# A change to a kernel

A Trainium2 kernel in raw Bass. Each change is traced through the code before it is run; then its result is given, and at the end why.

## The inputs

From the reference program:

~~~python
kernel_name = 'mk_gnn_preln_d2_gnn_r8_5acd78'
~~~

The reference program's inputs, by name, type and shape:

~~~text
x: float32 [12500, 64]
src: int32 [212500]
dst: int32 [212500]
edge_attr_16: float32 [212500, 16]
edge_type_8: int32 [212500]
L0_gnn_edge_matrix: float32 [8, 4096]
L0_gnn_w_ih: float32 [192, 64]
L0_gnn_w_hh: float32 [192, 64]
L0_gnn_b_ih: float32 [192]
L0_gnn_b_hh: float32 [192]
L1_gnn_W_att1: float32 [144, 144]
L1_gnn_b_att1: float32 [144]
L1_gnn_W_att2: float32 [1, 144]
L1_gnn_b_att2: float32 [1]
L1_gnn_W_lin: float32 [64, 64]
L1_gnn_b_lin: float32 [64]
L1_gnn_W_ih: float32 [192, 64]
L1_gnn_b_ih: float32 [192]
L1_gnn_W_hh: float32 [192, 64]
L1_gnn_b_hh: float32 [192]
~~~

## The kernel

This version passes the check below. Parts that the changes do not touch are left out, as marked.

~~~python
import concourse.bass as bass
from concourse import mybir
from contextlib import ExitStack
P = 128
N_NODES = 12500
N_EDGES = 212500
HID = 64
ATTR = 16
TYPES = 8
GATES = 3 * HID
H1 = 2 * HID + ATTR
BANK = 512
N_WIN = -(-N_NODES // P)
NW = 4 * -(-N_WIN // 4)
N_KEYS = NW
LAST_NODES = N_NODES - (N_WIN - 1) * P
COLS = 1664
SLOTS = P * COLS
TILES = SLOTS // P
LAST_COLS = N_EDGES - (P - 1) * COLS
N_PAD = SLOTS - N_EDGES
PAD_KEY = N_WIN * P
GV = 4
NS = 4
BODY = GV * NS
VISITS = BODY * -(-(-(-N_EDGES // P) + N_WIN - 1) // BODY)
LOOPS = VISITS // BODY
CS = 6
C_BODY = GV * CS
C_VISITS = C_BODY * -(-VISITS // C_BODY)
C_LOOPS = C_VISITS // C_BODY
VTAB = max(VISITS, C_VISITS)
VCHUNK = VTAB // 4
HW = N_WIN - 1
ROW_ONE = H1 + HID
ROW_SRC = ROW_ONE + 1
ROW = ROW_SRC + 1
REC0 = 2
REC1 = 3
BLOCKS = COLS // P
IDS = 4
BIG = float(1 << 20)
MASKED = float(1 << 100)
PARTS = 3
PW = PARTS * H1 // 2
EARLY = 8
PAIRS = [(a, w) for a in range(PARTS) for w in range(PARTS)][:-1]
BIAS0 = HID + GATES
BIAS = BIAS0 + HID + GATES + HID
AT_BLOCK = P // ATTR
AT_BLOCKS = TILES // AT_BLOCK
AT_LOOPS = AT_BLOCKS // 2
VGROUPS = VTAB // GV
EPS = 1.0e-5
SORT_COLS = 16
SORT_ROW = ATTR + IDS
KEPT = 128
TILE_GROUPS = TILES // GV
TILE_LOOPS = TILE_GROUPS // NS
COUNT_LOOPS = N_KEYS // NS
STREAMS = 4
HALVES = 2
R_STEP = HALVES * 4 + 1
STREAM_TILES = TILES // (STREAMS * HALVES)
RANK_LOOPS = STREAM_TILES // NS
G_LOOPS = NW // 4
G_PAIRS = 10
PAIR_LOOPS = NW // 2 // G_PAIRS
H_SLOTS = 5
FIRST_W = 20
T_PAIRS = NW // 2
AT_SQRT, AT_FLAG, AT_COUNTS, AT_SORT, AT_TURN, AT_BOUND = 7, 13, 16, 19, (22, 24), (27, 30, 32)
G_GROUP = 5
N_GROUPS = NW // 2 // G_GROUP
G_DEV, G_SQ, G_VAR, G_ROOT, G_SCALE = (G_GROUP + n for n in (1, 2, 3, 4, 6))
G_LAG = 2 * G_GROUP + 3
G_BANK = (2, 3, 7)
G_SLOTS = NW // 2 + G_LAG + 2
G_STORE = G_LAG + 5
RSQRT_BITS = 0x5f3759df
ROWS_A = 16 * ((P - 1) // 16)
class Chain:
    def __init__(self, eng, sem):
        self.eng, self.sem = eng, sem
        self.base = self.k = self.i = self.per = 0
    def body(self, i, per):
        if not self.per:
            self.base += self.k
        self.i, self.per, self.k = i, per, 0
    def end_body(self):
        assert self.k == self.per, (self.k, self.per)
        self.k = 0
    def end_loop(self, n):
        self.base += n * self.per
        self.i = self.per = self.k = 0
    def do(self, ins):
        self.k += 1
        ins.then_inc(self.sem, 1)
        return self.base + self.i * self.per + self.k
    def need(self, mark):
        self.eng.wait_ge(self.sem, mark)
    def link(self, ins):
        self.need(self.do(ins))
def first(i):
    return isinstance(i, int) and i == 0
def build(nc, x, src, dst, attr, etype, edge_matrix, w_ih0, w_hh0, b_ih0, b_hh0,
          w_att1, b_att1, w_att2, b_att2, w_lin, b_lin, w_ih1, b_ih1, w_hh1, b_hh1, out):
    f32, i32, bf16, u16 = mybir.dt.float32, mybir.dt.int32, mybir.dt.bfloat16, mybir.dt.uint16
    ALU = mybir.AluOpType
    ACT = mybir.ActivationFunctionType
    AX = mybir.AxisListType
    ENG = mybir.EngineType
    ds = bass.ds
    ctx = ExitStack()
    def sb(name, shape, dt=f32):
        return ctx.enter_context(nc.sbuf_tensor(name, shape, dt))
    def sem(name):
        return ctx.enter_context(nc.semaphore(name))
    def sems(name, n):
        return [sem(f"{name}{j}") for j in range(n)]
    def dram(name, shape, dt=f32):
        return nc.dram_tensor(name, shape, dt, kind="Internal").ap()
    def regs(engine, tab, v, top, n=GV):
        _, r = nc.values_load_multi_w_load_instructions(
            tab[0:1, ds(v, n)], engines=(engine,), min_val=0, max_val=top,
            skip_runtime_bounds_check_because="the table's entries are bounded when it is made")
        return r
    def per_group(t, a):
        return t.unsqueeze(2).to_broadcast([P, GV, a])
    with ctx:
        table = dram("msg_table", [NW * P * TYPES, HID])
        attr_d = dram("attr_by_dst", [SLOTS, ATTR])
        attrT_d = dram("attr_turned", [TILES * ATTR * len(PAIRS), P], bf16)
        wpair_d = dram("w_attr_parts", [ATTR, len(PAIRS) * H1], bf16)
        p_d = dram("src_part", [P, NW * PW])
        xs_d = dram("x_kept", [P, NW * HID])
        h_d = dram("h_kept", [P, NW * HID])
        h0T_d = dram("h0_turned", [HID, NW * P])
        hT_d = dram("h_turned", [HID, NW * P])
        rows_d = dram("rows_by_src", [SLOTS, ROW])
        sorted_d = dram("edges_by_dst", [SLOTS, SORT_ROW])
        wide = sb("wide", [P, max(NW * (HID + H1), N_WIN * PW)])
        xs = wide[:, 0:NW * HID].rearrange("p (w k) -> p w k", k=HID)
        big = wide[:, NW * HID:NW * (HID + H1)]
        h = sb("h", [P, NW, HID])
        acc_mem = sb("acc", [P, HID + NW * (HID + 1)])
        acc_flat = acc_mem[:, HID:HID + NW * (HID + 1)]
        acc = acc_flat.rearrange("p (w k) -> p w k", k=HID + 1)
        wbase_all = sb("wbase", [P, 1 + VTAB])
        wbase = wbase_all[:, 1:1 + VTAB]
        visits = sb("visits", [P, VTAB], i32)
        wwin, wtile, wslot, woff = (visits[32 * k:32 * k + 1, :] for k in range(4))
        wfirst = sb("wfirst", [1, VGROUPS], i32)
        wgot = sb("wgot", [1, VTAB // BODY], i32)
        kl_all = sb("kl_all", [P, VTAB], bf16)
        RING = 8700
        ring = sb("ring", [P, RING])
        ident = sb("ident", [P, P])
# ... lines 159 to 165 left out
        AT = sb("AT", [P, TYPES * HID])
# ... lines 167 to 172 left out
        wpair = sb("wpair", [P, H1], bf16)
# ... lines 174 to 197 left out
        before = sb("before", [P, 1], i32)
        out_of_order = sb("out_of_order", [P, 1])
        at = [0]
        def part(t, n, limit):
            at[0] += n
            assert at[0] <= limit, at[0]
            return t[:, at[0] - n:at[0]]
# ... lines 205 to 209 left out
        typ_i = planes[2].bitcast(i32)
        win = part(big, COLS // 2, NW * H1).bitcast(bf16)
        swin = part(big, COLS // 2, NW * H1).bitcast(bf16)
        mask = swin
        scan = part(big, COLS, NW * H1)
        A_g = big[:, 0:KEPT * HID].rearrange("p (t k) -> p t k", k=HID)
        idx_all = planes[3].bitcast(i32)
        src_T = scan
        swin_T = part(big, COLS // 2, NW * H1).bitcast(bf16)
        q_tab = big.rearrange("p (w j) -> p w j", j=H1)
        p_tab = wide[:, 0:N_WIN * PW].bitcast(bf16).rearrange("p (w j) -> p w j", j=PARTS * H1)
        iota_v = ring[:, 0:VTAB]
        vmask = ring[:, VTAB:2 * VTAB]
        t0 = 2 * VTAB
        iota_r = ring[:, 5100:5100 + VTAB]
        t_hT = ring[:, t0:t0 + 4 * P].rearrange("p (b s n) -> p b s n", b=2, s=2)
        t_out = ring[:, t0 + 4 * P:t0 + 4 * P + 2 * BANK].rearrange("p (s n) -> p s n", s=2)
        w_rest = ring[0:ATTR, 7000:7000 + H1]
        w_parts = ring[0:ATTR, 7200:7200 + PARTS * H1 // 2].bitcast(bf16).rearrange("k (a n) -> k a n", a=PARTS)
# ... lines 229 to 234 left out
        d_pos = ring[:, 8440:8440 + SORT_COLS].bitcast(i32)
        def groups(t, n, k, limit=RING):
            return part(t, n * GV * k, limit).rearrange("p (s u k) -> p s u k", s=n, u=GV)
        def marks(n=NS):
            return part(ring, n * GV, RING).rearrange("p (s u) -> p s u", s=n)
        def onehots(n=NS):
            return part(ring, n * GV * P // 2, RING).bitcast(bf16).rearrange("p (s u k) -> p s u k", s=n, u=GV)
        h0m = ring[:, 6780:6780 + H_SLOTS * 2 * P].rearrange("p (s u n) -> p s u n", s=H_SLOTS, u=2)
        at[0] = 0
        A_D = groups(ring, NS, P)
# ... lines 245 to 247 left out
        A_H = part(ring, 2 * HALVES * STREAMS * N_KEYS // 2, RING).bitcast(bf16).rearrange("p (b h s w) -> p b h s w", b=2, h=HALVES, s=STREAMS)
# ... lines 249 to 254 left out
        B_D = onehots()
        B_DT = groups(ring, NS, P)
# ... lines 257 to 260 left out
        B_at = onehots()
# ... lines 262 to 264 left out
        C_S = groups(ring, CS, P)
        C_W = groups(ring, 2, HID + 1)
        sel = part(ring, GV * P // 2, RING).bitcast(bf16)
        C_PT = part(ring, P, RING).bitcast(bf16).rearrange("p (s n) -> p s n", s=2)
        C_parts = part(ring, CS * PARTS * GV // 2, RING).bitcast(bf16).rearrange("p (s k) -> p s k", s=CS)
        C_kl = part(ring, CS * GV // 2, RING).bitcast(bf16).rearrange("p (s u) -> p s u", s=CS)
        C_mp = part(ring, CS * GV * PARTS // 2, RING).bitcast(bf16).rearrange("p (s u k) -> p s u k", s=CS, u=GV)
        C_raw, C_s, C_r, C_tm, C_pen, C_mo, C_mr, C_df, C_cr, C_mg, C_z, C_d, C_p = (marks(CS) for _ in range(13))
        C_zero, C_step = part(ring, GV, RING), part(ring, GV, RING)
        C_mn = part(ring, 1 + CS * GV, RING)
        at[0] = 0
        C_V = groups(h[:, :, :].rearrange("p w k -> p (w k)"), CS, ROW, NW * HID)
        spare = acc_flat
        at[0] = 0
        recs1 = part(spare, TILES * 2, NW * HID).rearrange("p (t k) -> p t k", k=2)
        P_hT = [t.rearrange("p (u k) -> p u k", u=2) for t in (AT[:, 0:2 * P], AT[:, 2 * P:4 * P])]
        P_out = seed[:, :, :].rearrange("p j n -> p (j n)")[:, 0:4 * PW].bitcast(bf16).rearrange("p (s u a k) -> p s u a k", s=2, u=2, a=PARTS)
        P_raw = ring[:, 2304:2304 + 4 * H1].rearrange("p (s u k) -> p s u k", s=2, u=2)
        P_rest = ring[:, 8190:8190 + 2 * H1].rearrange("p (u k) -> p u k", u=2)
        G_sq = ring[:, 3072:3072 + 4 * G_GROUP * HID].rearrange("p (b w k) -> p b w k", b=2, k=HID)
        at[0] = 0
        def pairs(n):
            return part(ring, 4 * n, RING).rearrange("p (s u n) -> p s u n", s=2, u=2)
# ... lines 288 to 294 left out
        banks = ctx.enter_context(nc.psum_tensor("banks", [P, 8 * BANK], f32))
        bank = [banks[:, j * BANK:(j + 1) * BANK] for j in range(8)]
        bank_b = [b.bitcast(bf16) for b in bank]
        def four(b, k):
            return b[:, 0:4 * k].rearrange("p (u k) -> p u k", u=4)
        def by_window(j):
            return banks[:, j * BANK:(j + 2) * BANK].rearrange("p (u n) -> p u n", u=2)
        def two(b, k):
            return b[:, 0:2 * k].rearrange("p (u k) -> p u k", u=2)
# ... lines 304 to 307 left out
        r_T, r_c = sem("r_T"), sem("r_c")
# ... lines 309 to 312 left out
        s_var, s_std, s_h, s_sq = sem("s_var"), sem("s_std"), sem("s_h"), sem("s_sq")
# ... lines 314 to 325 left out
        t_T, t_Tc, t_mm, t_cp = (sem(f"t_{k}") for k in ("T", "Tc", "mm", "cp"))
        s_bd, s_bp = sem("s_bd"), sem("s_bp")
        n_in, s_fold, s_dev = sem("g1_in"), sem("s_fold"), sem("s_dev")
# ... lines 329 to 333 left out
            sem(f"c_{k}") for k in ("add", "mn", "N", "kl", "S", "St", "STc", "pre", "sp", "pt", "pc", "MKt", "df", "cr", "mg", "d", "p", "W", "ag", "acc"))
        c_raw, c_s, c_mm = sem("c_raw"), sem("c_s"), sem("c_mm")
        kept = sem("kept")
        c_init, c_new, c_pen = sem("c_init"), sem("c_new"), sem("c_pen")
        g_T, g_Tc, g_mm, g_t, g_v, g_n, g_x = (sem(f"g0_{k}") for k in ("T", "Tc", "mm", "t", "v", "n", "x"))
        n_c = sem("g1_c")
        n_ones, s_final = sem("n_ones"), sem("s_final")
        N_CONST = 8
        N_CONSTB = 11
        N_CINIT = 8
        X_LOADS = [16, 32] + [0] * (CS - 2)
        H0_LOADS = [X_LOADS[j] + (16 * (NW // 2 // H_SLOTS) if j < H_SLOTS else 0) for j in range(CS)]
        C_LOADS = [H0_LOADS[j] + 16 * GV * C_LOOPS for j in range(CS)]
        def turn(eng, name):
            eng.sem_inc(turns[name], 1)
# ... lines 349 to 351 left out
        def weight(pieces, n, outs):
            j = len(turned)
            t = ring[0:n, P * j:P * (j + 1)]
            for w, c in pieces:
                loads.append((t[:, c:c + w.shape[1]], w))
            end = max(c + w.shape[1] for w, c in pieces)
            turned.append((t[:, 0:end], n, end, outs))
            return t
# ... lines 360 to 375 left out
        WCOPIES = sum(len(outs) for _, _, _, outs in turned)
# ... lines 377 to 381 left out
        N_WDMA = len(loads) + len(rows_of) + 3
        N_PADDED = 5
        N_CLEAR = 9
        attrT_t = attrT_d.rearrange("(t k) p -> t k p", k=P)
        rows_t = rows_d.rearrange("(t p) k -> t p k", p=P)
        def tile_of(t, r):
            return t[ds(r, 1), :, :].rearrange("a p k -> (a p) k")
        def run_ticks(eng, tick, depth, ch=None, per=0, ns=NS, loops=LOOPS):
            def body(i, slots, alive):
                for s in slots:
                    tick(i, s, {k: ((s - k) % ns, i if s >= k else i - 1) for k in range(depth) if alive(s, k)})
            def straight(i, slots, alive):
                body(i, slots, alive)
                if ch:
                    ch.base, ch.k = ch.base + ch.k, 0
            straight(0, range(ns), lambda s, k: s >= k)
            straight(1, range(ns), lambda s, k: True)
            if ch:
                ch.base -= 2 * per
            with eng.Fori(2, loops) as i:
                if ch:
                    ch.body(i, per)
                body(i, range(ns), lambda s, k: True)
                if ch:
                    ch.end_body()
            if ch:
                ch.end_loop(loops)
            straight(loops, range(depth - 1), lambda s, k: s < k)
        def written_out(tick, depth, n):
            for k in range(n + depth - 1):
                tick(k, {d: k - d for d in range(depth) if 0 <= k - d < n})
        def loop(eng, n, body, start=0):
            if start == 0:
                body(0)
                start = 1
            with eng.Fori(start, n) as i:
                body(i)
        def after(eng, s, t, j, back=0, slots=NS, incs=1):
            v = j * slots + (t + 1 - back)
            if not (isinstance(v, int) and v < 1):
                eng.wait_ge(s, v * incs)
        def after_c(eng, s, t, j, back=0, incs=1):
            after(eng, s, t, j, back, CS, incs)
        def after_g(eng, s, t, j, back=0, incs=1):
            after(eng, s, t, j, back, G_PAIRS, incs)
        def after2(eng, s, t, j, back=0, incs=1):
            after(eng, s, t, j, back, 2, incs)
        @block.sync
        def _(sp):
            sp.wait_ge(s_padded, N_PADDED)
            whole = (N_WIN - 1) * P
            sp.dma_start(xs[:, 0:FIRST_W, :], x[0:FIRST_W * P, :].rearrange("(w p) f -> p w f", p=P)).then_inc(c_in[0], 16)
            sp.wait_ge(s_padded, N_PADDED + N_CLEAR)
            for r, w in loads:
# ... lines 436 to 440 left out
            sp.dma_start(b2bc[:, :], b_att2.rearrange("(a n) -> a n", a=1).to_broadcast([P, 1])).then_inc(s_w, 16)
            sp.dma_start(xs[:, FIRST_W:N_WIN - 1, :], x[FIRST_W * P:whole, :].rearrange("(w p) f -> p w f", p=P)).then_inc(c_in[1], 16)
            sp.dma_start(xs[0:LAST_NODES, N_WIN - 1, :], x[whole:N_NODES, :]).then_inc(c_in[1], 16)
            sp.dma_start(attr_d[0:N_EDGES, :].rearrange("(a b) k -> a (b k)", a=500),
                         attr.rearrange("(a b) k -> a (b k)", a=500)).then_inc(s_attr, 16)
# ... lines 446 to 449 left out
            def store_table(i):
                for s in range(2):
                    sp.wait_ge(t_Tc, 2 * i + s + 1)
                    sp.dma_start(h0T_d[:, (2 * i + s) * P:(2 * i + s + 1) * P], t_hT[0:HID, i % 2, s, :]).then_inc(t_keep[i % 2], 16)
                for s in range(2):
                    sp.wait_ge(t_cp, 2 * i + s + 1)
                    sp.dma_start(table_w[2 * i + s], t_out[:, s, :]).then_inc(t_st[s], 16)
# ... lines 457 to 460 left out
            with sp.If(flag > 0):
                sp.wait_ge(s_attr, 48)
                attr_p = attr_d.rearrange("(p c) k -> p c k", p=P)
                def load_attr(i):
                    if not first(i):
                        sp.wait_ge(d_free, i)
                    sp.dma_start(d_rows[:, :, 0:ATTR], attr_p[:, ds(i * SORT_COLS, SORT_COLS), :]).then_inc(d_attr, 16)
                loop(sp, COLS // SORT_COLS, load_attr)
                sp.wait_ge(d_sent, 1)
# ... lines 470 to 481 left out
            sp.wait_ge(w_out, 16)
            sp.dma_start(wpair[:, :], wpair_d.rearrange("k (c n) -> (k c) n", n=H1)).then_inc(w_back, 16)
            def load_blocks(i):
                for j in range(2):
                    if not first(i):
                        sp.wait_ge(at_T, i * 2 * PARTS)
                    sp.dma_start(A_at[:, j, :].rearrange("p (t k) -> p t k", k=ATTR),
                                 at_src[ds(i * 2 + j, 1)].rearrange("a p t k -> (a p) t k")).then_inc(at_in[j], 16)
            loop(sp, AT_LOOPS, load_blocks)
            for b in range(2):
# ... lines 492 to 504 left out
                if j >= 0:
                    sp.wait_ge(p_p, j + 1)
                    sp.dma_start(p_d[:, j * 2 * PW:(j + 1) * 2 * PW],
                                 P_out[:, j % 2, :, :, :].rearrange("p u a k -> p (u a k)").bitcast(f32)).then_inc(p_st[j % 2], 16)
            for b in range(2):
                sp.wait_ge(t_keep[b], 16 * (T_PAIRS + G_LOOPS))
            sp.wait_ge(g_x, NW // 2)
            sp.dma_start(xs_d[:, :], wide[:, 0:NW * HID]).then_inc(kept, 16)
            sp.wait_ge(s_h, 2 + N_GROUPS)
            sp.dma_start(h_d[:, :], h[:, :, :].rearrange("p w k -> p (w k)")).then_inc(kept, 16)
            sp.wait_ge(b_pad, 3)
            sp.dma_start(rows_d[N_EDGES:N_EDGES + 3 * P, :].rearrange("(p a) k -> p (a k)", a=3),
                         padrows.rearrange("p a k -> p (a k)")).then_inc(b_padout, 16)
            sp.dma_start(rows_d[N_EDGES + 3 * P:SLOTS, :], padrows[0:N_PAD - 3 * P, 0, :]).then_inc(b_padout, 16)
            for stored in at_st:
                sp.wait_ge(stored, 16 * AT_LOOPS)
            def load_attrT(i):
                for s in range(NS):
                    r = regs(ENG.SP, wfirst, i * NS + s, TILES - GV, 1)
                    if not first(i):
                        sp.wait_ge(b_sc[s], 16 * GV * i)
                    sp.dma_start(B_at[:, s, :, :], attrT_t[ds(r[0], GV), :, :].rearrange("t k p -> k t p")).then_inc(b_in[s], 16)
            for k in range(EARLY):
                loop(sp, 4 * (k + 1), load_attrT, 4 * k)
                if k == 0:
                    sp.wait_ge(kept, 32)
                    for s in range(2):
                        sp.wait_ge(p_st[s], 16 * G_LOOPS)
                c = slice(k * NW * HID // EARLY, (k + 1) * NW * HID // EARLY)
                sp.dma_start(wide[:, c], p_d[:, c]).then_inc(p_back, 16)
            loop(sp, LOOPS, load_attrT, 4 * EARLY)
            sp.wait_ge(b_sent, 1)
            sp.wait_ge(b_padout, 32)
            sp.dma_start(wide[:, NW * HID:N_WIN * PW], p_d[:, NW * HID:N_WIN * PW]).then_inc(p_back, 16)
            sp.wait_ge(s_vtab, 2)
            def load_rows(i):
                for s in range(CS):
                    r = regs(ENG.SP, wtile, i * C_BODY + s * GV, TILES - 1)
                    after_c(sp, c_W, s, i, CS)
                    for u in range(GV):
                        sp.dma_start(C_V[:, s, u, :], tile_of(rows_t, r[u])).then_inc(c_in[s], 16)
            loop(sp, C_LOOPS, load_rows)
            n_w = 2 * G_PAIRS
            def back(c):
                sp.dma_start(hm[0:HID, c * n_w:(c + 1) * n_w, :].rearrange("p w n -> p (w n)"), hT_d[:, c * n_w * P:(c + 1) * n_w * P]).then_inc(c_in[c], 16)
                sp.dma_start(wide[:, c * n_w * HID:(c + 1) * n_w * HID], xs_d[:, c * n_w * HID:(c + 1) * n_w * HID]).then_inc(c_in[c], 16)
            def h_back(c):
                sp.dma_start(h[:, c * n_w:(c + 1) * n_w, :].rearrange("p w k -> p (w k)"), h_d[:, c * n_w * HID:(c + 1) * n_w * HID]).then_inc(c_in[c], 16)
            sp.wait_ge(c_pre, 2 * CS * C_LOOPS)
            back(0)
# ... lines 555 to 562 left out
            for c in range(PAIR_LOOPS):
                sp.wait_ge(g_x, NW // 2 + (c + 1) * G_PAIRS)
                k = slice(c * n_w, min((c + 1) * n_w, N_WIN - 1))
                sp.dma_start(x_out[:, k, :], xs[:, k, :]).then_inc(s_final, 16)
            sp.dma_start(out[whole:N_NODES, :], xs[0:LAST_NODES, N_WIN - 1, :]).then_inc(s_final, 16)
            sp.wait_ge(s_final, 16 * (PAIR_LOOPS + 1))
        @block.gpsimd
# ... lines 570 to 593 left out
                def scatter(i):
                    pool.wait_ge(d_attr, 16 * (i + 1))
                    pool.wait_ge(d_ready, i + 1)
                    turn(pool, "pool")
                    for c in range(SORT_COLS):
                        g.indirect_dma_start(
                            out=sorted_d[:, :], out_offset=bass.IndirectOffsetOnAxis(ap=d_pos[:, c:c + 1], axis=0),
                            in_=d_rows[:, c, :], in_offset=None).then_inc(d_sc, 16)
                    pool.wait_ge(d_sc, 16 * SORT_COLS * (i + 1))
                    pool.sem_inc(d_free, 1)
# ... lines 604 to 636 left out
            def send(i):
                for s in range(NS):
                    after(pool, b_row, s, i, incs=2)
                    after(pool, b_pos, s, i, incs=2)
                    turn(pool, "pool")
                    for u in range(GV):
                        g.indirect_dma_start(
                            out=rows_d[:, :], out_offset=bass.IndirectOffsetOnAxis(ap=B_pos[:, s, u:u + 1], axis=0),
                            in_=B_row[:, s, u, :], in_offset=None, bounds_check=SLOTS - 1, oob_is_err=False).then_inc(b_sc[s], 16)
# ... lines 646 to 707 left out
        def _(act):
# ... lines 709 to 721 left out
            act.wait_ge(s_const, N_CONST)
            def std(k, w):
                act.wait_ge(s_var, k)
                a.activation(small[:, NW + w.start:NW + w.stop], small[:, w], ACT.Sqrt, bias=eps_t[:, :], scale=1.0 / HID).then_inc(s_std, 1)
            def copy_plane(k):
                to = (src_T, idx_all)[k].rearrange("q (p j) -> q j p", j=BLOCKS)
                act.wait_ge(r_T, k + 1)
                for m in range(0, BLOCKS, 4):
                    c = min(4, BLOCKS - m)
                    last = a.copy(to[:, m:m + c, :], four(bank[4 + m // 4], P)[:, 0:c])
                last.then_inc(r_c, 1)
            std(1, slice(0, FIRST_W))
            def table_copies(k, stages):
# ... lines 735 to 752 left out
            for s in range(2):
                act.wait_ge(t_st[s], 16 * T_PAIRS)
            act.wait_ge(r_c, REC0)
            act.wait_ge(r_c, REC0)
            at_dst = attrT_d.rearrange("(b q c) p -> b q c p", q=P, c=len(PAIRS))
            def pick(i, k=None):
                for s in range(NS):
                    if i is not None:
                        if not first(i):
                            act.wait_ge(a_g[s], 16 * GV * i)
                        turn(act, "act")
                        a.copy(A_idx[:, s, :], idx_all[:, ds(i * BODY + s * GV, GV)]).then_inc(a_idx, 1)
                    if k is not None and s < PARTS:
                        for j in range(2):
# ... lines 767 to 780 left out
            T = NW // 2
            for k in range(G_SLOTS):
                if k < T:
                    act.wait_ge(g_T, k + 1)
                    if k >= H_SLOTS:
                        act.wait_ge(g_mm, k - H_SLOTS + 1)
                    a.copy(h0m[HID:P, k % H_SLOTS, :, :], two(bank[k % 2], P)[HID:P]).then_inc(g_Tc, 1)
                if 2 <= k < T + 2:
                    act.wait_ge(g_v, k - 1)
                    a.activation(G_n[:, k % 2, :, :], G_v[:, k % 2, :, :], ACT.Tanh).then_inc(g_n, 1)
                if 1 <= k < T + 1:
                    j = k - 1
                    act.wait_ge(g_mm, j + 1)
                    if j >= 2:
                        act.wait_ge(g_x, j - 1)
                    a.activation(G_t[:, j % 2, :, :], two(bank[G_BANK[j % 3]], 4 * HID)[:, :, HID:GATES], ACT.Tanh, scale=0.5).then_inc(g_t, 1)
                if k == T + 1:
                    act.wait_ge(r_pos, R_STEP * RANK_LOOPS)
                    a.copy(recs1[:, :, 0], src_T).then_inc(r_c, 1)
                    a.copy(recs1[:, :, 1], place_T).then_inc(r_c, 1)
                    act.wait_ge(r_c, 2 * REC0)
                g, step = divmod(k - G_SQ, G_GROUP)
                if 0 <= g < N_GROUPS and step == 0:
                    act.wait_ge(s_dev, g + 1)
                    if g >= 2:
                        act.wait_ge(s_var, 2 + g - 1)
                    a.activation(G_sq[:, g % 2, :, :], h[:, 2 * g * G_GROUP:2 * (g + 1) * G_GROUP, :], ACT.Square).then_inc(s_sq, 1)
                j = k - G_LAG
                if 0 <= j < T:
                    act.wait_ge(p_T, j + 1)
                    if j >= 2:
                        act.wait_ge(p_mm, j - 1)
                        act.wait_ge(t_keep[j % 2], 16 * (T_PAIRS + j // 2))
                    a.copy(P_hT[j % 2][0:HID, :, :], two(bank[4], P)[0:HID]).then_inc(p_Tc, 1)
                j = k - G_LAG - 1
                if 0 <= j < T:
                    act.wait_ge(p_mm, j + 1)
                    if j >= 2:
                        act.wait_ge(p_p, j - 1)
                    a.copy(q_tab[:, 2 * j:2 * j + 2, :], by_window(5)[:, :, H1:2 * H1]).then_inc(p_q, 1)
                    a.copy(P_raw[:, j % 2, :, :], by_window(5)[:, :, 0:H1]).then_inc(p_raw, 1)
            act.wait_ge(b_pad, 3)
            def rows(i, s, stages):
                if 0 in stages:
                    after(act, b_DT, s, i)
                    after(act, b_hr, s, i, NS)
                    a.copy(B_DT[:, s, :, :], four(bank_b[s % 2], P)).then_inc(b_DTc, 1)
                if 1 in stages:
                    t, j = stages[1]
# ... lines 830 to 832 left out
                    for half in range(2):
                        a.copy(B_row[:, t, 2 * half:2 * half + 2, 0:ROW_ONE],
                               two(bank[2 + 2 * (t % 2) + half], ROW_ONE)).then_inc(b_row, 1)
            run_ticks(act, rows, 2)
            act.wait_ge(s_vtab, 2)
# ... lines 838 to 869 left out
            def update1(i, s, stages):
                if 0 in stages:
                    after_g(act, g_T, s, i + PAIR_LOOPS)
                    a.copy(hm[HID:P, ds((i * G_PAIRS + s) * 2, 2), :], two(bank[s % 2], P)[HID:P]).then_inc(g_Tc, 1)
                if 2 in stages:
                    t, j = stages[2]
# ... lines 876 to 884 left out
        def _(pe):
# ... lines 886 to 889 left out
            for j, (t, n, end, _) in enumerate(turned):
                tr(bank[j // 4][0:end, (j % 4) * P:(j % 4) * P + n], t, ident[0:n, 0:n]).then_inc(s_wT, 1)
            pe.wait_ge(s_wcopied, WCOPIES)
            mm(bank[5][:, 0:GATES], raw_lin, whh1T[:, :], start=True, stop=True).then_inc(s_fold, 1)
            pe.wait_ge(s_h, 1)
            def flag_sum():
                pe.wait_ge(s_flagp, 1)
                mm(bank[4][0:1, 3 * P:3 * P + 1], out_of_order[:, :], ones[:, 0:1], start=True, stop=True).then_inc(s_tot, 1)
            def visit_counts(k):
                pe.wait_ge(s_cnt, k + 1)
                mm(bank[4][:, 0:N_KEYS], ones[:, :], cnt[:, :], start=True, stop=True)
                mm(bank[4][:, P:P + N_KEYS], tri[:, :], cnt[:, :], start=True, stop=True)
                mm(bank[4][0:N_KEYS, 2 * P:2 * P + 1], cnt[:, :], ones[:, 0:1], start=True, stop=True).then_inc(s_tot, 1)
            def turn_plane(k):
                pe.wait_ge(s_kA, k + 1)
                if k:
                    pe.wait_ge(r_c, k)
                for j in range(BLOCKS):
                    last = tr(bank[4 + j // 4][:, (j % 4) * P:(j % 4 + 1) * P], planes[k][:, j * P:(j + 1) * P], ident[:, :])
                last.then_inc(r_T, 1)
            def bound(step):
                K = N_KEYS
# ... lines 912 to 948 left out
            def visit_tables(k):
                K = N_KEYS
# ... lines 951 to 967 left out
            for j in range(BLOCKS):
# ... lines 969 to 973 left out
                last.then_inc(s_kl, 1)
            pe.wait_ge(r_c, REC0)
            pe.wait_ge(s_constb, N_CONSTB)
            pe.wait_ge(a_zero, 1)
            def turn_blocks(i, a):
                for j in range(2):
                    if a == 0:
                        pe.wait_ge(at_in[j], 16 * (i + 1))
                    if not (first(i) and a == 0):
                        pe.wait_ge(at_cp, i * 2 * PARTS + 2 * (a - 1) + j + 1)
                    last = mm(bank[6 + j][:, 0:P], A_at[:, j, :], ident[:, :], start=True, stop=a == 0)
                    for b in range(a):
                        last = mm(bank[6 + j][:, 0:P], minus_b[:, :], A_atT[:, j, b, :], start=False, stop=b == a - 1)
                    last.then_inc(at_T, 1)
            def below(k, b):
                for half in range(HALVES):
                    pe.wait_ge(r_H, HALVES * k + half + 1)
                    mm(bank[4 + half][:, 0:STREAMS * N_KEYS], tri_b[:, :], A_H[:, b, half, :, :].rearrange("p s w -> p (s w)"),
                       start=False, stop=False, skip_group_check=True).then_inc(r_mm, 1)
            def rest(i, s):
                for half in range(HALVES):
                    pe.wait_ge(r_pos, R_STEP * (i - COUNT_LOOPS) + HALVES * s + half + 1)
                    mm(bank[4 + half][:, 0:STREAMS * N_KEYS], rest_b[:, :], A_H[:, s % 2, half, :, :].rearrange("p s w -> p (s w)"),
                       start=False, stop=False, skip_group_check=True).then_inc(r_mm, 1)
            def sums0(i, blocks=False, ranks=False):
                got = pe.value_load(wgot[0:1, ds(i, 1)], min_val=16 * GV, max_val=16 * GV * TILE_LOOPS)
                for s in range(NS):
# ... lines 1001 to 1033 left out
            T = NW // 2
            pe.wait_ge(p_ones, 2)
            for k in range(G_SLOTS):
                if k < T:
                    if k >= 2:
                        pe.wait_ge(g_Tc, k - 1)
                    for u in range(2):
                        w = (2 * k + u) * (HID + 1)
                        last = tr(bank[k % 2][:, u * P:(u + 1) * P], acc_mem[:, w:w + 2 * HID], ident[:, :])
                    last.then_inc(g_T, 1)
                j = k - 1
                if 0 <= j < T:
# ... lines 1046 to 1051 left out
                        mm(b, ones_b[:, :], bias3[:, 0:BIAS0], start=True, stop=False)
                        last = mm(b, h0m[:, j % H_SLOTS, u, :], wst0[:, :], start=False, stop=True)
                    last.then_inc(g_mm, 1)
                j = k - G_LAG
                if 0 <= j < T:
                    pe.wait_ge(s_h, 2 + j // G_GROUP + 1)
                    if j >= 1:
                        pe.wait_ge(p_Tc, j)
                    for u in range(2):
                        last = tr(bank[4][0:HID, u * P:(u + 1) * P], h[:, 2 * j + u, :], ident[:, :])
                    last.then_inc(p_T, 1)
                j = k - G_LAG - 1
                if 0 <= j < T:
                    pe.wait_ge(p_Tc, j + 1)
                    if j >= 1:
                        pe.wait_ge(p_raw, j)
                    for u in range(2):
                        last = mm(bank[5 + u][:, 0:2 * H1], P_hT[j % 2][:, u, :], wab[:, :], start=True, stop=True)
                    last.then_inc(p_mm, 1)
# ... lines 1071 to 1073 left out
            def rows(i, s, stages):
# ... lines 1075 to 1080 left out
                if 1 in stages:
                    t, j = stages[1]
                    r = regs(ENG.PE, wwin, j * BODY + t * GV, N_WIN - 1)
                    o = regs(ENG.PE, woff, j * BODY + t * GV, GV - 1)
                    pe.wait_ge(b_in[t], 16 * (j + 1))
                    after(pe, b_DTc, t, j)
                    after(pe, b_row, t, j, 2, incs=2)
                    for u in range(GV):
                        b = bank[2 + 2 * (t % 2) + u // 2][:, (u % 2) * ROW_ONE:(u % 2 + 1) * ROW_ONE]
                        w = ds(r[u], 1)
                        mm(b[:, 0:H1], B_DT[:, t, u, :], q_tab[:, w, :].rearrange("p a k -> p (a k)"), start=True, stop=False)
                        mm(b[:, 0:H1], B_at[:, t, ds(o[u], 1), :].rearrange("p a k -> p (a k)"), wpair[:, :], start=False, stop=True)
                        last = mm(b[:, H1:ROW_ONE], B_DT[:, t, u, :], h[:, w, :].rearrange("p a k -> p (a k)"), start=True, stop=True)
                    last.then_inc(b_hr, 1)
            run_ticks(pe, rows, 2)
            pe.wait_ge(b_row, 2 * NS * LOOPS)
            visit_tables(1)
            pe.wait_ge(s_vtab, 2)
            pe.wait_ge(p_back, 16 * (EARLY + 1))
            pe.wait_ge(c_init, N_CINIT)
            def tick(i, s, stages):
                if 1 in stages:
# ... lines 1103 to 1137 left out
                if 2 in stages:
# ... lines 1139 to 1141 left out
                    turn(pe, "pe")
                    tr(bank_b[1][0:PARTS * GV, 0:P], C_parts[:, t, :], ident_b[:, :]).then_inc(c_pt, 1)
                if 5 in stages:
                    t, j = stages[5]
# ... lines 1146 to 1154 left out
            def update1(k, stages):
                if 0 in stages:
# ... lines 1157 to 1159 left out
                    for u in range(2):
                        last = tr(bank[k % 2][:, u * P:(u + 1) * P], G_c[:, k % 2, u, :], ident[:, :])
                    last.then_inc(g_T, 1)
                if 1 in stages:
                    k = stages[1]
# ... lines 1165 to 1177 left out
        def _(dve):
# ... lines 1179 to 1194 left out
            def per_row(t, n):
                return t.unsqueeze(2).to_broadcast([P, n, HID])
            def deviations(w, total, n):
                ch.link(v.scalar_tensor_tensor(h[:, w, :], per_row(total, n), -1.0 / HID, xs[:, w, :], ALU.mult, ALU.add))
            def scaled(w, std, n):
                ch.link(v.reciprocal(std, std))
                v.scalar_tensor_tensor(h[:, w, :], h[:, w, :], 0.0, per_row(std, n), ALU.max, ALU.mult).then_inc(s_h, 1)
            def normalise(k, w):
                n = w.stop - w.start
                flat = slice(w.start * HID, w.stop * HID)
                sq = acc_flat[:, flat].rearrange("p (w k) -> p w k", k=HID)
                var, std, mean = (small[:, j * NW + w.start:j * NW + w.stop] for j in range(3))
                ch.link(v.tensor_reduce(mean, xs[:, w, :], AX.X, ALU.add))
                deviations(w, mean, n)
                ch.link(v.tensor_tensor(sq, h[:, w, :], h[:, w, :], ALU.mult))
                v.tensor_reduce(var, sq, AX.X, ALU.add).then_inc(s_var, 1)
                dve.wait_ge(s_std, k)
                scaled(w, std, n)
# ... lines 1213 to 1217 left out
            def count(c, ids, out, w):
                c.link(v.tensor_scalar(out, ids, iota[:, ds(w, 1)], None, ALU.is_equal, ALU.add, accum_out=cnt[:, ds(w, 1)]))
            def windows(c, to, ids):
                c.link(v.tensor_scalar(scan.bitcast(i32), ids, 7, None, ALU.arith_shift_right))
                c.link(v.tensor_copy(to, scan.bitcast(i32)))
# ... lines 1223 to 1274 left out
            K = N_KEYS
            def totals(k):
                dve.wait_ge(s_tot, k + 2)
                if k:
                    v.tensor_copy(cc[k][0:K, :], bank[4][0:K, 2 * P:2 * P + 1]).then_inc(s_cc, 1)
                tot, incl = small[:, 3 * P:3 * P + K], small[:, 2 * P:2 * P + K]
                ch.link(v.tensor_copy(tot, bank[4][:, 0:K]))
                ch.link(v.tensor_tensor_scan(incl, tot, tot, 0.0, ALU.add, ALU.max))
                ch.link(v.tensor_tensor(incl, incl, tot, ALU.subtract))
                ch.link(v.tensor_tensor(place0[:, :], incl, bank[4][:, P:P + K], ALU.add))
# ... lines 1285 to 1322 left out
                    def by_group(row):
                        return row[:, c].rearrange("a (g u) -> a g u", u=GV)
# ... lines 1325 to 1337 left out
            def place(w, where, ch):
                ch.link(v.tensor_scalar(mask, win, iota[:, ds(w, 1)], None, ALU.is_equal))
                ch.link(v.tensor_tensor_scan(scan, mask, mask, place0[:, ds(w, 1)], ALU.add, ALU.max))
                turn(dve, "dve")
                ch.link(v.copy_predicated(where, mask.bitcast(u16), scan))
# ... lines 1343 to 1349 left out
                def stage(i):
                    dch.body(i, 3)
                    if not first(i):
                        dve.wait_ge(d_free, i)
                    c = ds(i * SORT_COLS, SORT_COLS)
                    for k, t in enumerate((dst_i, src_i, typ_i)):
                        dch.link(v.tensor_copy(d_rows[:, :, ATTR + k].bitcast(i32), t[:, c]))
                    v.tensor_scalar(d_pos, d_place[:, c], -1.0, None, ALU.add).then_inc(d_ready, 1)
                    dch.end_body()
# ... lines 1359 to 1398 left out
            for q in range(4):
                c = slice(q * VCHUNK, (q + 1) * VCHUNK)
                ch.link(v.tensor_tensor(kl_all[:, c], bank[q][:, 0:VCHUNK], wbase[:, c], ALU.subtract))
            dve.wait_ge(r_c, REC0)
            ch.link(v.tensor_copy(place_T.bitcast(i32), src_T))
            ch.link(v.tensor_scalar(place_T.bitcast(i32), place_T.bitcast(i32), 7, None, ALU.arith_shift_right))
# ... lines 1405 to 1410 left out
            def add0(i, s):
                r = regs(ENG.DVE, wwin, i * BODY + s * GV, N_WIN - 1)
                after(dve, a_mm, s, i)
                for u in range(GV):
                    if not (first(i) and s == 0 and u == 0):
                        dve.wait_ge(a_acc, i * BODY + s * GV + u)
                    t = acc[:, ds(r[u], 1), 0:HID].rearrange("p a k -> p (a k)")
                    v.tensor_tensor(t, t, bank[s][:, u * HID:(u + 1) * HID], ALU.add).then_inc(a_acc, 1)
            def rank_onehot(i, s, half):
                dve.wait_ge(r_mm, 4 * ((i - COUNT_LOOPS) * NS + s) + 1)
                v.tensor_tensor(A_H[:, s % 2, half, :, :], iota_b[:, 0:N_KEYS].unsqueeze(1).to_broadcast([P, STREAMS, N_KEYS]),
                                A_w[:, half, :, s:s + 1].to_broadcast([P, STREAMS, N_KEYS]), ALU.is_equal).then_inc(r_H, 1)
            def rank(i, s, half):
                dve.wait_ge(r_mm, 4 * ((i - COUNT_LOOPS) * NS + s) + 5 + half)
                for j in range(STREAMS):
                    m = v.scalar_tensor_tensor(A_pick[:, half, j, :], A_H[:, s % 2, half, j, :], 1.0, bank[4 + half][:, j * N_KEYS:(j + 1) * N_KEYS],
                                               ALU.mult, ALU.mult, accum_out=A_to[:, half, j, s:s + 1])
                m.then_inc(r_pos, 1)
            def of_loop(t, i):
                return t.rearrange("p (h s k) -> p h s k", h=HALVES, s=STREAMS)[:, :, :, ds((i - COUNT_LOOPS) * NS, NS)]
            def sums0(i, counts=False, ranks=False):
                ch.body(i, 1 + (NS if counts else 0) + (1 if ranks else 0))
                ch.link(v.tensor_copy(A_kl, kl_all[:, ds(i * BODY, BODY)]))
# ... lines 1434 to 1472 left out
            def candidate(j, t, gates, sT, sV):
                after_g(dve, sT, t, j)
                ch.link(v.scalar_tensor_tensor(G_u[:, t % 2, :, :], G_t[:, t % 2, :, 0:HID], 1.0, gates[:, :, GATES:4 * HID], ALU.add, ALU.mult))
                v.scalar_tensor_tensor(G_v[:, t % 2, :, :], G_u[:, t % 2, :, :], 0.5, gates[:, :, 0:HID], ALU.mult, ALU.add).then_inc(sV, 1)
            def mix(j, t, hid, sN):
                after_g(dve, sN, t, j)
                ch.link(v.tensor_tensor(G_d[:, t % 2, :, :], hid, G_n[:, t % 2, :, :], ALU.subtract))
                ch.link(v.scalar_tensor_tensor(G_e[:, t % 2, :, :], G_t[:, t % 2, :, HID:2 * HID], 1.0, G_d[:, t % 2, :, :], ALU.add, ALU.mult))
                ch.link(v.scalar_tensor_tensor(G_d[:, t % 2, :, :], G_e[:, t % 2, :, :], 0.5, G_n[:, t % 2, :, :], ALU.mult, ALU.add))
            for t in P_hT:
                v.memset(t[HID:HID + 1, :, :], 1.0).then_inc(p_ones, 1)
            n = 2 * G_GROUP
            def of_group(g):
                w = slice(g * n, (g + 1) * n)
                return (w,) + tuple(small[:, j * NW + w.start:j * NW + w.stop] for j in range(3))
            def spread(g):
                w, _, _, total = of_group(g)
                dve.wait_ge(g_x, (g + 1) * G_GROUP)
                ch.link(v.tensor_reduce(total, xs[:, w, :], AX.X, ALU.add))
                v.scalar_tensor_tensor(h[:, w, :], per_row(total, n), -1.0 / HID, xs[:, w, :], ALU.mult, ALU.add).then_inc(s_dev, 1)
            def root(k, n_of_slot):
                g, late = divmod(k - G_ROOT, G_GROUP)
                if not (0 <= g < N_GROUPS and late < 2):
                    return
                _, var, std, t = of_group(g)
                step = 6 * late + n_of_slot
                dve.wait_ge(s_std, 2 + 12 * g + step) if step else dve.wait_ge(s_var, 2 + g + 1)
                if step == 0:
                    m = v.tensor_scalar(var, var, 1.0 / HID, EPS, ALU.mult, ALU.add)
                elif step == 1:
                    m = v.tensor_scalar(std.bitcast(i32), var.bitcast(i32), 1, None, ALU.arith_shift_right)
                elif step == 2:
                    m = v.tensor_scalar(std.bitcast(i32), std.bitcast(i32), -1.0, float(RSQRT_BITS), ALU.mult, ALU.add)
                elif step % 3 == 0:
                    m = v.scalar_tensor_tensor(t, std, -0.5, var, ALU.mult, ALU.mult)
                elif step % 3 == 1:
                    m = v.tensor_tensor(t, t, std, ALU.mult)
                else:
                    m = v.scalar_tensor_tensor(std, t, 1.5, std, ALU.add, ALU.mult)
                m.then_inc(s_std, 1)
            T = NW // 2
            for k in range(G_SLOTS):
# ... lines 1515 to 1528 left out
                if 0 <= j < T:
                    ch.need(m)
                    v.tensor_tensor(xs[:, w, :], xs[:, w, :], d, ALU.add).then_inc(g_x, 1)
                root(k, 3)
                if k < T:
# ... lines 1534 to 1543 left out
                    spread(g)
                g, rest = divmod(k - G_VAR, G_GROUP)
                if 0 <= g < N_GROUPS and rest == 0:
                    dve.wait_ge(s_sq, g + 1)
                    v.tensor_reduce(of_group(g)[1], G_sq[:, g % 2, :, :], AX.X, ALU.add).then_inc(s_var, 1)
                g, rest = divmod(k - G_SCALE, G_GROUP)
                if 0 <= g < N_GROUPS and rest == 0:
                    w, _, std, _ = of_group(g)
                    dve.wait_ge(s_std, 2 + 12 * (g + 1))
                    v.scalar_tensor_tensor(h[:, w, :], h[:, w, :], 0.0, per_row(std, n), ALU.max, ALU.mult).then_inc(s_h, 1)
            dve.wait_ge(r_c, 2 * REC0)
            v.memset(B_row[:, :, :, ROW_ONE:ROW], 1.0).then_inc(b_pad, 1)
            v.memset(padrows, 0.0).then_inc(b_pad, 1)
            dve.wait_ge(b_pad, 2)
            v.memset(padrows[:, :, ROW_SRC], float(PAD_KEY)).then_inc(b_pad, 1)
            dve.wait_ge(s_constb, N_CONSTB)
            def rows(i):
                ch.body(i, (3 + GV) * NS)
                for s in range(NS):
# ... lines 1563 to 1596 left out
            def tick(i, s, stages):
                def add_sums(u):
                    k = acc[:, ds(r[u], 1), :].rearrange("p a k -> p (a k)")
                    return v.scalar_tensor_tensor(k, k, C_cr[:, t6, u:u + 1], bank[6 + t6 % 2][:, u * (HID + 1):(u + 1) * (HID + 1)],
                                                  ALU.mult, ALU.add)
                def score(u):
                    v.scalar_tensor_tensor(C_V[:, t1, u, 0:H1], C_V[:, t1, u, 0:H1], 0.0, w2bc[:, :], ALU.max, ALU.mult,
                                           accum_out=C_raw[:, t1, u:u + 1]).then_inc(c_raw, 1)
                def add_parts(half):
                    c = slice(2 * half, 2 * half + 2)
                    v.tensor_tensor(C_V[:, t1, c, 0:H1], two(bank[2 + half], H1), C_V[:, t1, c, 0:H1], ALU.add).then_inc(c_add, 1)
                if 0 in stages:
                    after_c(dve, c_kl, s, i)
# ... lines 1610 to 1689 left out
_INS = ['x', 'src', 'dst', 'edge_attr_16', 'edge_type_8', 'L0_gnn_edge_matrix', 'L0_gnn_w_ih', 'L0_gnn_w_hh',
        'L0_gnn_b_ih', 'L0_gnn_b_hh', 'L1_gnn_W_att1', 'L1_gnn_b_att1', 'L1_gnn_W_att2', 'L1_gnn_b_att2',
        'L1_gnn_W_lin', 'L1_gnn_b_lin', 'L1_gnn_W_ih', 'L1_gnn_b_ih', 'L1_gnn_W_hh', 'L1_gnn_b_hh']
_OUTS = [((12500, 64), 'float32')]
def kernel(**inputs):
# ... lines 1695 to 1700 left out
    for name in _INS:
        a = _np.ascontiguousarray(inputs[name])
        arrays[f"in_{name}_dram"] = a
        args.append(nc.dram_tensor(f"in_{name}_dram", a.shape, _mybir.dt.from_np(a.dtype), kind="ExternalInput").ap())
    for i, (shape, dtype) in enumerate(_OUTS):
        dt = _mybir.dt.from_np(_np.dtype(dtype))
        args.append(nc.dram_tensor(f"out_{i}_dram", shape, dt, kind="ExternalOutput").ap())
# ... lines 1708 to 1711 left out
~~~

## The check

Each version is built for the chip and then run in the instruction-level simulator with its race detector on. The run must end, and the outputs must be finite and agree with the reference within bounds. A version can fail by a data race, a semaphore race, a deadlock, NaN or inf, wrong values, a read of memory that it has not written, or a refusal by the build. The simulator fills memory that was never written with NaN and refuses most reads of bytes that still belong to an earlier tile.

## Change 1, to the kernel above

~~~diff
--- before.py
+++ after.py
@@ -74,6 +74,7 @@
 N_GROUPS = NW // 2 // G_GROUP
 G_DEV, G_SQ, G_VAR, G_ROOT, G_SCALE = (G_GROUP + n for n in (1, 2, 3, 4, 6))
 G_LAG = 2 * G_GROUP + 3
+G_RECS = 28
 G_BANK = (2, 3, 7)
 G_SLOTS = NW // 2 + G_LAG + 2
 G_STORE = G_LAG + 5
@@ -139,10 +140,13 @@
         hT_d = dram("h_turned", [HID, NW * P])
         rows_d = dram("rows_by_src", [SLOTS, ROW])
         sorted_d = dram("edges_by_dst", [SLOTS, SORT_ROW])
-        wide = sb("wide", [P, max(NW * (HID + H1), N_WIN * PW)])
+        wide = sb("wide", [P, NW * (HID + ROW_ONE)])
         xs = wide[:, 0:NW * HID].rearrange("p (w k) -> p w k", k=HID)
         big = wide[:, NW * HID:NW * (HID + H1)]
-        h = sb("h", [P, NW, HID])
+        h_flat = wide[:, NW * ROW_ONE:NW * (HID + ROW_ONE)]
+        h = h_flat.rearrange("p (w k) -> p w k", k=HID)
+        qh = wide[:, NW * HID:NW * (HID + ROW_ONE)].rearrange("p (w k) -> p w k", k=ROW_ONE)
+        q_tab, h2 = qh[:, :, 0:H1], qh[:, :, H1:ROW_ONE]
         acc_mem = sb("acc", [P, HID + NW * (HID + 1)])
         acc_flat = acc_mem[:, HID:HID + NW * (HID + 1)]
         acc = acc_flat.rearrange("p (w k) -> p w k", k=HID + 1)
@@ -216,7 +220,6 @@
         idx_all = planes[3].bitcast(i32)
         src_T = scan
         swin_T = part(big, COLS // 2, NW * H1).bitcast(bf16)
-        q_tab = big.rearrange("p (w j) -> p w j", j=H1)
         p_tab = wide[:, 0:N_WIN * PW].bitcast(bf16).rearrange("p (w j) -> p w j", j=PARTS * H1)
         iota_v = ring[:, 0:VTAB]
         vmask = ring[:, VTAB:2 * VTAB]
@@ -273,7 +276,8 @@
         C_zero, C_step = part(ring, GV, RING), part(ring, GV, RING)
         C_mn = part(ring, 1 + CS * GV, RING)
         at[0] = 0
-        C_V = groups(h[:, :, :].rearrange("p w k -> p (w k)"), CS, ROW, NW * HID)
+        rows_mem = wide[:, N_WIN * PW:NW * (HID + ROW_ONE)]
+        C_V = groups(rows_mem, CS, ROW, NW * (HID + ROW_ONE) - N_WIN * PW)
         spare = acc_flat
         at[0] = 0
         recs1 = part(spare, TILES * 2, NW * HID).rearrange("p (t k) -> p t k", k=2)
@@ -511,7 +515,7 @@
             sp.wait_ge(g_x, NW // 2)
             sp.dma_start(xs_d[:, :], wide[:, 0:NW * HID]).then_inc(kept, 16)
             sp.wait_ge(s_h, 2 + N_GROUPS)
-            sp.dma_start(h_d[:, :], h[:, :, :].rearrange("p w k -> p (w k)")).then_inc(kept, 16)
+            sp.dma_start(h_d.rearrange("p (w k) -> p w k", k=HID), h2).then_inc(kept, 16)
             sp.wait_ge(b_pad, 3)
             sp.dma_start(rows_d[N_EDGES:N_EDGES + 3 * P, :].rearrange("(p a) k -> p (a k)", a=3),
                          padrows.rearrange("p a k -> p (a k)")).then_inc(b_padout, 16)
@@ -794,7 +798,8 @@
                     if j >= 2:
                         act.wait_ge(g_x, j - 1)
                     a.activation(G_t[:, j % 2, :, :], two(bank[G_BANK[j % 3]], 4 * HID)[:, :, HID:GATES], ACT.Tanh, scale=0.5).then_inc(g_t, 1)
-                if k == T + 1:
+                if k == G_RECS:
+                    act.wait_ge(g_T, G_RECS - 1)
                     act.wait_ge(r_pos, R_STEP * RANK_LOOPS)
                     a.copy(recs1[:, :, 0], src_T).then_inc(r_c, 1)
                     a.copy(recs1[:, :, 1], place_T).then_inc(r_c, 1)
@@ -804,7 +809,7 @@
                     act.wait_ge(s_dev, g + 1)
                     if g >= 2:
                         act.wait_ge(s_var, 2 + g - 1)
-                    a.activation(G_sq[:, g % 2, :, :], h[:, 2 * g * G_GROUP:2 * (g + 1) * G_GROUP, :], ACT.Square).then_inc(s_sq, 1)
+                    a.activation(G_sq[:, g % 2, :, :], h2[:, 2 * g * G_GROUP:2 * (g + 1) * G_GROUP, :], ACT.Square).then_inc(s_sq, 1)
                 j = k - G_LAG
                 if 0 <= j < T:
                     act.wait_ge(p_T, j + 1)
@@ -1058,7 +1063,7 @@
                     if j >= 1:
                         pe.wait_ge(p_Tc, j)
                     for u in range(2):
-                        last = tr(bank[4][0:HID, u * P:(u + 1) * P], h[:, 2 * j + u, :], ident[:, :])
+                        last = tr(bank[4][0:HID, u * P:(u + 1) * P], h2[:, 2 * j + u, :], ident[:, :])
                     last.then_inc(p_T, 1)
                 j = k - G_LAG - 1
                 if 0 <= j < T:
@@ -1088,9 +1093,8 @@
                     for u in range(GV):
                         b = bank[2 + 2 * (t % 2) + u // 2][:, (u % 2) * ROW_ONE:(u % 2 + 1) * ROW_ONE]
                         w = ds(r[u], 1)
-                        mm(b[:, 0:H1], B_DT[:, t, u, :], q_tab[:, w, :].rearrange("p a k -> p (a k)"), start=True, stop=False)
-                        mm(b[:, 0:H1], B_at[:, t, ds(o[u], 1), :].rearrange("p a k -> p (a k)"), wpair[:, :], start=False, stop=True)
-                        last = mm(b[:, H1:ROW_ONE], B_DT[:, t, u, :], h[:, w, :].rearrange("p a k -> p (a k)"), start=True, stop=True)
+                        mm(b, B_DT[:, t, u, :], qh[:, w, :].rearrange("p a k -> p (a k)"), start=True, stop=False)
+                        last = mm(b[:, 0:H1], B_at[:, t, ds(o[u], 1), :].rearrange("p a k -> p (a k)"), wpair[:, :], start=False, stop=True)
                     last.then_inc(b_hr, 1)
             run_ticks(pe, rows, 2)
             pe.wait_ge(b_row, 2 * NS * LOOPS)
@@ -1489,7 +1493,9 @@
                 w, _, _, total = of_group(g)
                 dve.wait_ge(g_x, (g + 1) * G_GROUP)
                 ch.link(v.tensor_reduce(total, xs[:, w, :], AX.X, ALU.add))
-                v.scalar_tensor_tensor(h[:, w, :], per_row(total, n), -1.0 / HID, xs[:, w, :], ALU.mult, ALU.add).then_inc(s_dev, 1)
+                if g >= 4:
+                    dve.wait_ge(r_c, 2 * REC0)
+                v.scalar_tensor_tensor(h2[:, w, :], per_row(total, n), -1.0 / HID, xs[:, w, :], ALU.mult, ALU.add).then_inc(s_dev, 1)
             def root(k, n_of_slot):
                 g, late = divmod(k - G_ROOT, G_GROUP)
                 if not (0 <= g < N_GROUPS and late < 2):
@@ -1550,7 +1556,7 @@
                 if 0 <= g < N_GROUPS and rest == 0:
                     w, _, std, _ = of_group(g)
                     dve.wait_ge(s_std, 2 + 12 * (g + 1))
-                    v.scalar_tensor_tensor(h[:, w, :], h[:, w, :], 0.0, per_row(std, n), ALU.max, ALU.mult).then_inc(s_h, 1)
+                    v.scalar_tensor_tensor(h2[:, w, :], h2[:, w, :], 0.0, per_row(std, n), ALU.max, ALU.mult).then_inc(s_h, 1)
             dve.wait_ge(r_c, 2 * REC0)
             v.memset(B_row[:, :, :, ROW_ONE:ROW], 1.0).then_inc(b_pad, 1)
             v.memset(padrows, 0.0).then_inc(b_pad, 1)
~~~

### Trace

1. The diff, hunk by hunk.
   - `G_RECS = 28` is new.
   - `wide` grows to NW*(HID+ROW_ONE). `h` becomes its tail. `qh` has a window stride of ROW_ONE, and `q_tab` and `h2` are its two column ranges.
   - The old `q_tab` over `big` is removed.
   - `C_V` moves from `h` to `wide[:, N_WIN * PW:...]`.
   - The `h_d` store reads `h2`.
   - ACT's two `recs1` copies move from slot `T + 1` to slot `G_RECS`, with an added `g_T` wait.
   - ACT's Square and PE's `p_T` transposes read `h2`.
   - In PE's `rows`, the q and h matmuls merge into one of 208 columns.
   - DVE's `spread` writes `h2` and waits for `r_c >= 2 * REC0` when `g >= 4`. The scale step works on `h2`.

2. Sizes. N_WIN = 98, NW = 100, H1 = 144, ROW_ONE = 208, ROW = 210, PW = 216. The old `wide` has max(20800, 21168) = 21168 floats, plus 6400 for `h`, giving 27568. The new one has 100*272 = 27200. SBUF use shrinks by 1472 bytes per partition, so space is not a problem.

3. Layout in `wide`: `xs` 0..6400, `big` 6400..20800, `h` 20800..27200. `q_tab[w]` starts at 6400+208w with 144 columns, and `h2[w]` follows with 64. The last `h2` ends at 6400+20800 = 27200, in bounds. `C_V` starts at 21168 and has 6032 floats for 6*4*210 = 5040, so the `part` assertion holds.

4. Does the merged matmul break accumulation? `b` is 208 columns at offset 0 or 208 of one bank, ending at 416 <= 512. The q|h product with `start=True` writes all 208 columns, then the attribute product adds to columns 0..144 with `start=False`. The next u starts only after that add, and the Trainium skill says matmuls complete in program order. Clearing the bank's bits for u=1 therefore hurts no open group. The h columns receive a single product. This is sound.

5. Do early `h2` writes destroy `src_T` before it is copied? Previously `q_tab` pairs 0..36 were written before the copies at slot 51, covering 74*144 = 10656 columns of `big`. Since that version passes, `src_T` (= `scan`, inside `big`) lies at or beyond 10656. Now groups 0..3 write `h2` up to 40*208 = 8320. ACT's q copies before slot 28 are j = 0..13, up to 28*208 = 5824. Group 4 would reach 10400 and group 5 would reach 12480. The new wait at `g >= 4` protects this. The exact start of `place_T` is in left-out lines.

6. Do the moved `recs1` copies clobber `acc` data? `recs1` is 3328 floats of `acc_flat`. Window w's state is at 65w, so windows 0..51 cover 3380 floats. PE's transposes of pairs 0..25 cover those, pair 26 starts at window 52, and its overlapping read starts at `acc_mem` column 3380, which is `acc_flat` 3316, inside `recs1`. The added `g_T >= 27` covers pairs 0..26, including that one. Pair 27 starts at `acc_flat` 3446, clear of it. DVE's own reads of this state, if any, are not fully printed.

7. Can the new DVE wait be met? The semaphore is `r_c`. Its printed increments are one per `copy_plane` (`last.then_inc(r_c, 1)`, planes 0 and 1, giving REC0 = 2) and one for each of the two `recs1` copies. ACT itself follows the latter with `act.wait_ge(r_c, 2 * REC0)`, which is exactly 4. So `r_c >= 4` is reached only after ACT passes the block `if k == G_RECS`, at slot 28.

8. What must ACT pass before slot 28? The slots are a Python loop, so ACT's waits come in program order. The Square block is `g, step = divmod(k - G_SQ, G_GROUP)`. With G_GROUP = 5, the tuple gives G_DEV = 6, G_SQ = 7, G_VAR = 8, G_ROOT = 9 and G_SCALE = 11. Squares therefore come at k = 7 (g=0), 12 (g=1), 17 (g=2), 22 (g=3), 27 (g=4), 32 (g=5). At k = 27, divmod(20, 5) = (4, 0), and N_GROUPS = 10 admits g = 4. The line `act.wait_ge(s_dev, g + 1)` demands s_dev >= 5.

9. Who raises `s_dev` to 5? Only the `scalar_tensor_tensor` in `spread` carries `.then_inc(s_dev, 1)`, once per group. Groups 0..3 run without the new wait, giving s_dev = 4. The fifth increment is in `spread(4)`, directly behind `dve.wait_ge(r_c, 2 * REC0)`. That wait needs ACT's slot 28.

10. Is there a way round? DVE at `spread(4)` holds on r_c = 2 < 4. ACT at slot 27 holds on s_dev = 4 < 5, before it reaches the `recs1` copies of slot 28. The recs block does stand above Square within one slot, but slot 27's Square precedes slot 28's recs. DVE's slot numbering plays no part, because the dependence is on group 4's own increment. In the old code `spread` had no `r_c` wait, so this cycle did not exist. Nothing else printed increments `s_dev`, and an unseen extra `r_c` increment would contradict ACT's exact 2 + 2 = 4.

11. The remaining places. The `h_d` store reads a strided `h2` into a matching [P, 100, 64] view, and contiguous 256-byte runs are legal. `p_back` over 6400..21168 waits for `b_sent` and lands on `q_tab`/`h2` only after the rows are done. It stops exactly where `C_V` begins. `h_back` writes `h` after `c_pre`; the lines closing its last `C_V` readers are partly left out. PE and ACT readers of `h2` keep `s_h` and `s_dev`.

12. Weighing: the layout and the merged matmul hold on the printed lines. The cycle between ACT slot 27 (`s_dev >= 5`) and DVE `spread(4)` (`r_c >= 4`) closes on every schedule, midway through layer 0's update. The forecast is a deadlock.

Verdict before the run: it deadlocks (chance of passing: 3 in 100).

### Result

The version deadlocked.

~~~text
DeadlockException: Deadlock detected!
simulate(): machine quiescent with 17 timeline(s) still parked — deadlock:
  core 0 I-16748: parked on SemWait { wait: SyncWait { sync_type: semaphore, id: 111, ant_name: Some("r_c"), wait_mode: sem_ge_imm, wait_value: Some(4), wait_reg: None }, receive_overhead_ns: 7 }
  core 0 I-3396: parked on SemWait { wait: SyncWait { sync_type: semaphore, id: 182, ant_name: Some("p_raw"), wait_mode: sem_ge_imm, wait_value: Some(14), wait_reg: None }, receive_overhead_ns: 8 }
  core 0 I-5929: parked on SemWait { wait: SyncWait { sync_type: semaphore, id: 199, ant_name: Some("s_dev"), wait_mode: sem_ge_imm, wait_value: Some(5), wait_reg: None }, receive_overhead_ns: 4 }
[cut]
~~~

## Trying a fix

Steps 7 to 10 found this: `r_c` 4 is parked in `spread(4)`, `s_dev` 5 in ACT's slot 27; `p_raw` 14 follows. The guard can start beyond group 4: its end, 10400, is below step 5's bound of 10656.

~~~diff
--- before.py
+++ after.py
@@ -1494,5 +1494,5 @@
                 dve.wait_ge(g_x, (g + 1) * G_GROUP)
                 ch.link(v.tensor_reduce(total, xs[:, w, :], AX.X, ALU.add))
-                if g >= 4:
+                if g >= 5:
                     dve.wait_ge(r_c, 2 * REC0)
                 v.scalar_tensor_tensor(h2[:, w, :], per_row(total, n), -1.0 / HID, xs[:, w, :], ALU.mult, ALU.add).then_inc(s_dev, 1)
~~~

Group 4 now raises `s_dev` to 5, so ACT passes slot 27 and makes the copies in slot 28; group 5, ending at 12480, still waits for them. Group 4's 10400 columns stay below the 10656 that the passing kernel overwrote before copying. The remaining risks are an unseen reader in that range, the left-out start of `place_T`, or a fault in the later `C_V` and `h_back` phases that the deadlock hid. Chance of passing: 84 in 100.

The patched version passed the check.

The pass confirms that group 5 can wait for the copies while group 4 goes ahead; the patched version was not run on a chip. The patch cures the fault and keeps every part of the change. It gives up only the order of group 4's write after the copies. That this write is harmless rests partly on left-out lines. The merged matmul and the moved `C_V` were not tested alone.

## Why change 1 failed

The deciding rule comes from the code: a wait must not depend on work queued behind what it blocks. Before the change `h` was a tensor of its own, so `spread` overwrote nothing that the `recs1` copies read and had no wait on `r_c`. A chip would hang too (not run); the Trainium skill's page on debugging hangs lists unsatisfiable semaphore waits as a cause.

The trace in hindsight. Steps 8 to 10 decided it, and they hold.

Step 5 infers the start of `src_T` from the passing kernel, because the lines before it in `big` are left out, and it leaves `place_T` open. Steps 6 and 11 also leave reads open: any DVE reads of the state, and the last `C_V` readers before `h_back`. Step 10 reasons that no unseen `r_c` increment exists, which the parked wait at 4 bears out. The patched version's pass, with the same layout, merged matmul and moved copies, settles the remaining doubts for the simulator. The trace named no second fault, and the run showed none.

To carry over. When a change adds a cross-engine wait inside a software-pipelined loop written out in Python, list every wait that the signalling engine passes before its increment. Check that none needs, directly or through a third engine, an increment standing behind the new wait, at any group to which the guard applies.
